# A change to a kernel

A Trainium2 kernel in Tile. Each change is traced through the code before it is run; then its result is given, and at the end why.

## The inputs

The reference program's inputs, by name, type and shape:

~~~text
x: float32 [8, 256, 512]
ctx_2048: float32 [8, 256, 512]
L0_xattn_Wh: float32 [4, 128, 128]
L0_xattn_wg_w: float32 [512, 512]
L0_xattn_wo_w: float32 [512, 512]
L0_xattn_gn_gamma: float32 [512]
L0_xattn_gn_beta: float32 [512]
L0_ffn_w1: float32 [1408, 512]
L0_ffn_w2: float32 [512, 1408]
L0_ffn_w3: float32 [1408, 512]
L1_xattn_Wi: float32 [1536, 16]
L1_xattn_bi: float32 [16]
L1_xattn_Wf: float32 [1536, 16]
L1_xattn_bf: float32 [16]
L1_xattn_ln_scale: float32 [512]
L1_ffn_norm_w: float32 [512]
L1_ffn_gate_w: float32 [32, 512]
L1_ffn_w13: float32 [32, 512, 512]
L1_ffn_w2: float32 [32, 256, 512]
L1_ffn_shared_gate_w: float32 [512, 256]
L1_ffn_shared_up_w: float32 [512, 256]
L1_ffn_shared_down_w: float32 [256, 512]
~~~

## The kernel

This version passes the check below. Parts that the changes do not touch are left out, as marked.

~~~python
import math
from contextlib import ExitStack
import numpy as np
import concourse.bass as bass
import concourse.tile as tile
from concourse import mybir
from concourse._compat import with_exitstack
from concourse.masks import make_identity, make_upper_triangular
F32 = mybir.dt.float32
BF16 = mybir.dt.bfloat16
I32 = mybir.dt.int32
U32 = mybir.dt.uint32
AF = mybir.ActivationFunctionType
ALU = mybir.AluOpType
AX = mybir.AxisListType
PSUM = bass.MemoryType.PSUM
DRAM = bass.MemoryType.DRAM
P = 128
D = 512
KD = D // P
B = 8
S = 256
T = B * S
NT = T // P
CH = 512
NCH = T // CH
H0 = 4
HD0 = 128
FF = 1408
NF = FF // P
H1 = 16
HD1 = 32
E = 32
TOPK = 4
CAP = 2 * T * TOPK // E
NJ = CAP // P
SLOTS = [448] + [384] * 2 + [352] * 3 + [320] * 6 + [288] * 7 + [256] * 6 + [240] * 4 + [224] * 3
BLOCKS = [[min(P, n - a) for a in range(0, n, P)] for n in SLOTS]
FULL = [n // P for n in SLOTS]
REST = [NJ - n for n in FULL]
FI = 256
MAGIC = 12582912.0
class Ctx:
    pass
def layernorm(g, out, x, eps):
    nc = g.nc
    st = g.small.tile([P, 6], F32, tag="st", name="st")
    nc.vector.bn_stats(st, x)
    mv = g.small.tile([P, 2], F32, tag="mv", name="mv")
    nc.vector.bn_aggr(mv, st)
    sd = g.small.tile([P, 1], F32, tag="sd", name="sd")
    nc.scalar.activation(sd, mv[:, 1:2], AF.Sqrt, bias=eps)
    rs = g.small.tile([P, 1], F32, tag="rs", name="rs")
    nc.vector.reciprocal(rs, sd)
    nc.vector.tensor_scalar(out, x, mv[:, 0:1], rs, ALU.subtract, ALU.mult)
def rsqrt(g, x, n):
    nc = g.nc
    r = g.small.tile([P, n], F32, tag="rsq", name="rsq")
    t = g.small.tile([P, n], F32, tag="rsqt", name="rsqt")
    ri = r.bitcast(I32)
    nc.vector.tensor_scalar(ri, x.bitcast(I32), 1, None, ALU.arith_shift_right)
    nc.vector.tensor_scalar(ri, ri, -1, 0x5F3759DF, ALU.mult, ALU.add)
    for n in range(3):
        nc.vector.tensor_mul(t, r, r)
        nc.vector.scalar_tensor_tensor(t, t, -0.5, x, ALU.mult, ALU.mult)
        nc.vector.scalar_tensor_tensor(r, t, 1.5, r, ALU.add, ALU.mult)
        yield r
def norm_stats(g, mv, x):
    st = g.small.tile([P, 6], F32, tag="st", name="st")
    g.nc.vector.bn_stats(st, x)
    g.nc.vector.bn_aggr(mv, st)
def transpose_blocks(g, pool, src, n, dtype, ident, tag):
    pt = pool.tile([P, n, P], dtype, tag=tag, name="pt")
    for k in range(n):
        g.nc.tensor.transpose(pt[:, k, :], src[:, k * P : (k + 1) * P], ident)
    return pt
def setup(g, ctx, tc):
    nc = g.nc
    g.const = const = ctx.enter_context(tc.tile_pool(name="const", bufs=1, reuse_waits="tile"))
    g.small = ctx.enter_context(tc.tile_pool(name="small", bufs=4, reuse_waits="tile"))
    xp = ctx.enter_context(tc.tile_pool(name="resid", bufs=1, reuse_waits="tile"))
    g.X = [xp.tile([P, D], F32, tag=f"x{i}", name=f"x{i}") for i in range(NT)]
    g.ident = const.tile([P, P], F32, tag="ident", name="ident")
    make_identity(nc, g.ident)
    g.identb = const.tile([P, P], BF16, tag="identb", name="identb")
    nc.vector.tensor_copy(g.identb, g.ident)
    g.ones = const.tile([P, S], F32, tag="ones", name="ones")
    nc.vector.memset(g.ones, 1.0)
    g.eps = {}
    for n, v in (("ln", 1e-5), ("gn", 1e-3), ("n", 1e-6 * math.sqrt(1e-6)), ("magic", MAGIC), ("-magic", -MAGIC)):
        t = const.tile([P, 1], F32, tag=f"eps_{n}", name=f"eps_{n}")
        nc.vector.memset(t, v)
        g.eps[n] = t
class TernaryWeights:
    COLS = 1536
    def __init__(self, g, pool, stage, ps):
        self.g, self.stage, self.ps = g, stage, ps
        g.wq, g.iw = [], g.const.tile([P, 3], F32, tag="iw", name="iw")
        self.pieces, self.sc = [], []
        for n, (src, kb, cols) in enumerate(((g.w1T, KD, FF), (g.w3T, KD, FF), (g.w2T, NF, D))):
            g.wq.append(pool.tile([P, kb, cols], BF16, tag=f"wq{n}", name=f"wq{n}"))
# ... lines 102 to 104 left out
            self.sc.append(g.const.tile([P, 1], F32, tag=f"wsc{n}", name=f"wsc{n}"))
        self.part = stage.tile([P, 3, KD], F32, tag="wpart", name="wpart", bufs=1)
# ... lines 107 to 110 left out
    def load(self, n, src, a, z, cols):
        w = self.stage.tile([P, self.COLS], F32, tag="wst", name="wst", bufs=2)[:, : (z - a) * cols]
        self.g.nc.sync.dma_start(
            out=w.rearrange("p (k f) -> p k f", f=cols), in_=src.rearrange("(k p) f -> p k f", p=P)[:, a:z]
        )
        return w
    def add(self):
        if self.to_add:
            piece, m = self.to_add.pop(0)
            w = self.load(*piece)
            self.g.nc.scalar.activation(w, w, AF.Abs, accum_out=self.part[:, piece[0], m : m + 1])
    def scale(self, n):
        nc, g = self.g.nc, self.g
        tot = self.ps.tile([P, KD], F32, tag="t", name="wtot", bufs=1)
        nc.tensor.matmul(tot, lhsT=g.ones[:, :P], rhs=self.part[:, n], start=True, stop=True)
        mean = g.small.tile([P, 1], F32, tag="wmean", name="wmean")
        nc.vector.tensor_reduce(mean, tot, AX.X, ALU.add)
        nc.vector.tensor_scalar(mean, mean, 1.0 / (D * FF), 1e-5, ALU.mult, ALU.max)
        nc.vector.reciprocal(self.sc[n], mean)
        nc.vector.reciprocal(g.iw[:, n : n + 1], self.sc[n])
# ... lines 131 to 145 left out
def layer0_attention(g, tc, cp, qpool):
    nc = g.nc
    g.fin = qpool
    g.mv = qpool.tile([P, NT, 2], F32, tag="mv16", name="mv16")
    g.rs = qpool.tile([P, NT], F32, tag="rs16", name="rs16")
    g.begun = []
    with ExitStack() as ctx:
        wp = ctx.enter_context(tc.tile_pool(name="a0w", bufs=1, reuse_waits="tile"))
        work = ctx.enter_context(tc.tile_pool(name="a0work", bufs=2, reuse_waits="tile"))
        ps = ctx.enter_context(tc.tile_pool(name="a0ps", bufs=1, space=PSUM, reuse_waits="tile"))
        Wh = wp.tile([P, H0, HD0], F32, tag="Wh", name="Wh")
        nc.sync.dma_start(out=Wh, in_=g.Wh.rearrange("h d e -> d h e"))
        g.ctxT = [cp.tile([P, KD, CH], F32, tag=f"ctxT{c}", name=f"ctxT{c}") for c in range(NCH)]
# ... lines 159 to 165 left out
        wg = wp.tile([P, KD, D], F32, tag="wg", name="wg")
        nc.sync.dma_start(out=wg, in_=g.wg.rearrange("(k p) f -> p k f", p=P))
        dec = wp.tile([P, H0, S + P], F32, tag="dec", name="dec")
        nc.sync.dma_start(out=dec, in_=g.decay)
        gam = wp.tile([P, D], F32, tag="gam", name="gam")
        nc.sync.dma_start(out=gam, in_=g.gamma.partition_broadcast(P))
        bet = wp.tile([P, D], F32, tag="bet", name="bet")
        nc.sync.dma_start(out=bet, in_=g.beta.partition_broadcast(P))
        wo = wp.tile([P, KD, D], F32, tag="wo", name="wo")
        nc.sync.dma_start(out=wo, in_=g.wo.rearrange("(k p) f -> p k f", p=P))
        xnT = [wp.tile([P, KD, CH], F32, tag=f"xnT{c}", name=f"xnT{c}") for c in range(NCH)]
        AT = [dec[:, h, :] for h in range(H0)]
        ternary = TernaryWeights(g, qpool, work, ps)
        WhT = work.tile([P, H0, HD0], F32, tag="wyT", name="WhT")
        nc.scalar.copy(WhT, transpose_blocks(g, ps, Wh.rearrange("p h e -> p (h e)"), H0, F32, g.ident, "t"))
        pG = ps.tile([P, H0, HD0], F32, tag="pv", name="pG")
        for h in range(H0):
            nc.tensor.matmul(pG[:, h], lhsT=WhT[:, h], rhs=WhT[:, h], start=True, stop=True)
        G = wp.tile([P, H0, HD0], F32, tag="G", name="G")
        nc.scalar.copy(G, pG)
        V = {}
        def values(b, j):
            c, o = divmod(b * S + j * P, CH)
            pv = ps.tile([P, D], F32, tag="pv", name="pv")
            for h in range(H0):
                nc.tensor.matmul(
                    pv[:, h * HD0 : (h + 1) * HD0], lhsT=g.ctxT[c][:, h, o : o + P], rhs=Wh[:, h, :],
                    start=True, stop=True,
                )
            vj = work.tile([P, D], F32, tag=f"v{j}", name=f"v{j}")
            nc.scalar.copy(vj, pv)
            V.setdefault(b, []).append(vj)
        zero = work.tile([P, S + P], BF16, tag="zero", name="zero", bufs=1)
        nc.vector.memset(zero, 0.0)
        sums = [ps.tile([P, S + P], F32, tag=f"s{h}", name=f"s{h}") for h in range(H0)]
        for h in range(H0):
            nc.tensor.matmul(sums[h], lhsT=zero[:, :P], rhs=zero, start=True, stop=False)
        def stats(i):
            mv = g.small.tile([P, 2], F32, tag="mv", name="mv")
            norm_stats(g, mv, g.X[i])
            sd = g.small.tile([P, 1], F32, tag="sd", name="sd")
            nc.scalar.activation(sd, mv[:, 1:2], AF.Sqrt, bias=g.eps["ln"])
            return mv, sd
        def normed(i, mv, sd):
            nc.vector.reciprocal(sd, sd)
            xn = work.tile([P, D], F32, tag="y", name="xn")
            nc.vector.tensor_scalar(xn, g.X[i], mv[:, 0:1], sd, ALU.subtract, ALU.mult)
            c, o = divmod(i * P, CH)
            nc.scalar.copy(xnT[c][:, :, o : o + P], transpose_blocks(g, ps, xn, KD, F32, g.ident, "t"))
        def queries(c, h):
            pq = ps.tile([P, CH], F32, tag="pq", name="pq", bufs=2)
            nc.tensor.matmul(pq, lhsT=G[:, h, :], rhs=xnT[c][:, h, :], start=True, stop=True)
            q = work.tile([P, CH], F32, tag="wy", name="q")
            nc.vector.tensor_copy(q, pq)
            return q
        def scores(c, h, q):
            for o in range(0, CH, S):
                last = c == NCH - 1 and o == CH - S
                k = g.ctxT[c][:, h, o : o + S]
                nc.tensor.matmul(sums[h][:, :S], lhsT=k[:, :P], rhs=q[:, o : o + S], start=False, stop=False)
                nc.tensor.matmul(sums[h][:, S:], lhsT=k[:, P:], rhs=q[:, o + P : o + S], start=False, stop=last)
        of, q = {0: stats(0)}, {}
# ... lines 228 to 240 left out
        def gate(i):
            c, o = divmod(i * P, CH)
            pw = ps.tile([P, D], F32, tag="pq", name="pw", bufs=2)
            for k in range(KD):
                nc.tensor.matmul(
                    pw, lhsT=xnT[c][:, k, o : o + P], rhs=wg[:, k, :], start=k == 0, stop=k == KD - 1
                )
            return pw
# ... lines 249 to 253 left out
        def centered(i):
            raw = work.tile([P, D], F32, tag="raw", name="raw")
            nc.sync.dma_start(out=raw, in_=g.ctx[i * P : (i + 1) * P, :])
            by_head = raw.rearrange("p (h d) -> p h d", d=HD1)
            mean = g.small.tile([P, H1], F32, tag="mean", name="mean")
            nc.vector.tensor_reduce(mean, by_head, AX.X, ALU.add)
            nc.vector.tensor_scalar(mean, mean, 1.0 / HD1, None, ALU.mult)
            nc.gpsimd.tensor_sub(by_head, by_head, mean.unsqueeze(2).to_broadcast([P, H1, HD1]))
            nc.gpsimd.memset(by_head[:, :, HD1 - 1 :], 1.0)
            nc.gpsimd.dma_start(out=g.vc_d[i * P : (i + 1) * P, :], in_=raw)
        def attended(i):
            b, j = divmod(i, 2)
            v = V[b]
            po = ps.tile([P, D], F32, tag=f"s{j}", name="po")
# ... lines 268 to 274 left out
            y = work.tile([P, D], F32, tag="y", name="y")
# ... lines 276 to 279 left out
        def gated(pw, y):
            wy = work.tile([P, D], F32, tag="wy", name="wy")
            nc.vector.scalar_tensor_tensor(wy, pw, 0.0, y, ALU.max, ALU.mult)
            return wy
        def turned(wy):
            wyT = work.tile([P, KD, P], F32, tag="wyT", name="wyT")
            nc.scalar.copy(wyT, transpose_blocks(g, ps, wy, KD, F32, g.ident, "t"))
            return wyT
        def output(i, wyT):
            pz = ps.tile([P, D], F32, tag=f"s{2 + i % 2}", name="pz")
            for k in range(KD):
                nc.tensor.matmul(pz, lhsT=wyT[:, k, :], rhs=wo[:, k, :], start=k == 0, stop=k == KD - 1)
            nc.vector.tensor_add(g.X[i], pz, g.X[i])
            norm_stats(g, g.mv[:, i, :], g.X[i])
# ... lines 294 to 316 left out
def quantize(g, out, tmp, x):
    nc = g.nc
    am = g.small.tile([P, 1], F32, tag="am", name="am")
    nc.vector.tensor_reduce(am, x, AX.X, ALU.max, apply_absolute_value=True)
    inv = g.small.tile([P, 1], F32, tag="qi", name="qi")
    nc.vector.tensor_scalar(inv, am, 1e-5, 1.0 / 127.0, ALU.max, ALU.mult)
    sc = g.small.tile([P, 1], F32, tag="qs", name="qs")
    nc.vector.reciprocal(sc, inv)
    nc.scalar.activation(tmp, x, AF.Identity, bias=g.eps["magic"], scale=sc)
    nc.vector.tensor_scalar(out, tmp, MAGIC, 127.0, ALU.subtract, ALU.min)
    return inv
def ffn_input(g, work, i):
# ... lines 329 to 333 left out
    xn = work.tile([P, D], F32, tag="y", name="xn")
    nc.vector.tensor_scalar(xn, g.X[i], g.mv[:, i, 0:1], g.rs[:, i : i + 1], ALU.subtract, ALU.mult)
    xq = work.tile([P, D], BF16, tag="xq", name="xq")
    ix = quantize(g, xq, xn, xn)
    s13 = g.fin.tile([P, 2], F32, tag="s13", name="s13", bufs=4)
    nc.vector.tensor_scalar(s13, g.iw[:, :2], ix, None, ALU.mult)
    return xq, s13
def ffn_turned(g, ps, xq, s13):
    pt = transpose_blocks(g, ps, xq, KD, BF16, g.identb, "t")
    xqT = g.fin.tile([P, KD, P], BF16, tag="xqT", name="xqT", bufs=3)
    g.nc.scalar.copy(xqT, pt)
    return xqT, s13[:, 0:1], s13[:, 1:2]
def layer0_ffn(g, tc):
# ... lines 347 to 349 left out
    with tc.tile_pool(name="f0work", bufs=2, reuse_waits="tile") as work, tc.tile_pool(name="f0ps", bufs=2, space=PSUM, reuse_waits="tile") as ps:
        def hidden(i, xqT, s1, s3):
            h = work.tile([P, FF], F32, tag="h", name="h")
            for a, z in chunks:
                p1 = ps.tile([P, 512], F32, tag="p1", name="p1")
                p3 = ps.tile([P, 512], F32, tag="p3", name="p3")
# ... lines 356 to 360 left out
                sg = work.tile([P, 512], F32, tag="sg", name="sg")
# ... lines 362 to 365 left out
            hq = work.tile([P, FF], BF16, tag="hq", name="hq", bufs=3)
            ih = quantize(g, hq, h, h)
            s2 = work.tile([P, 1], F32, tag="s2", name="s2", bufs=4)
            nc.vector.tensor_mul(s2, ih, g.iw[:, 2:3])
            return hq, s2
        def output(i, hq, s2):
            hqT = work.tile([P, NF, P], BF16, tag="hqT", name="hqT")
            for a in range(0, NF, 8):
                n = min(8, NF - a)
                pt = transpose_blocks(g, ps, hq[:, a * P :], n, BF16, g.identb, "t")
                nc.scalar.copy(hqT[:, a : a + n, :], pt)
            py = ps.tile([P, D], F32, tag="py", name="py")
            for f in range(NF):
                nc.tensor.matmul(py, lhsT=hqT[:, f, :], rhs=w2[:, f, :], start=f == 0, stop=f == NF - 1)
            nc.vector.scalar_tensor_tensor(g.X[i], py, s2, g.X[i], ALU.mult, ALU.add)
# ... lines 381 to 388 left out
def split3(nc, pool, x, name):
    parts = [pool.tile(x.shape, BF16, tag=f"{name}{n}", name=f"{name}{n}") for n in range(3)]
    rest = x
    for n, part in enumerate(parts):
        nc.vector.tensor_copy(part, rest)
        if n < 2:
            r = pool.tile(x.shape, F32, tag=f"{name}r{n}", name=f"{name}r{n}")
            nc.vector.tensor_sub(r, rest, part)
            rest = r
    return parts
def layer1_attention(g, tc):
    nc = g.nc
    HG = 4
    with ExitStack() as ctx:
        dr = ctx.enter_context(tc.tile_pool(name="a1dram", bufs=1, space=DRAM))
        wp = ctx.enter_context(tc.tile_pool(name="a1w", bufs=1, reuse_waits="tile"))
        qT = g.qT
        gw, nw = g.early
        lns = wp.tile([P, D], F32, tag="lns", name="lns")
        nc.gpsimd.dma_start(out=lns, in_=g.ln_scale.partition_broadcast(P))
        bif = wp.tile([P, 2], F32, tag="bif", name="bif")
        nc.gpsimd.dma_start(out=bif, in_=g.bif)
        W = wp.tile([P, 3 * KD, 2 * H1], F32, tag="Wif", name="Wif")
        nc.gpsimd.dma_start(out=W[:, :, :H1], in_=g.Wi.rearrange("(k p) h -> p k h", p=P))
        nc.gpsimd.dma_start(out=W[:, :, H1:], in_=g.Wf.rearrange("(k p) h -> p k h", p=P))
        Wkv = wp.tile([P, KD, 2 * H1], F32, tag="Wkv", name="Wkv")
        nc.vector.tensor_add(Wkv, W[:, KD : 2 * KD, :], W[:, 2 * KD :, :])
        late = wp.tile([P, P], F32, tag="late", name="late")
# ... lines 417 to 420 left out
        lateb = wp.tile([P, P], BF16, tag="lateb", name="lateb")
        nc.vector.tensor_copy(lateb, late)
        KR = 3 * HG + 3
        head = wp.tile([P, HG], F32, tag="head", name="head")
# ... lines 425 to 430 left out
        left = [wp.tile([P, KD, S], BF16, tag=f"left{n}", name=f"left{n}") for n in range(2)]
# ... lines 432 to 434 left out
        right = [wp.tile([P, KD, HG, S], BF16, tag=f"right{n}", name=f"right{n}") for n in range(2)]
# ... lines 436 to 438 left out
        parts_d = dr.tile([2, 3, P, S], BF16, tag="parts_d", name="parts_d")
        turn = wp.tile([P, HG, HD1 + 1], F32, tag="turn", name="turn")
# ... lines 441 to 444 left out
        em = wp.tile([P, 2, P], F32, tag="em", name="em")
        with tc.tile_pool(name="a1ps1", bufs=2, space=PSUM, reuse_waits="tile") as ps, tc.tile_pool(name="a1front", bufs=2, reuse_waits="tile") as work, tc.tile_pool(name="a1gate", bufs=1, reuse_waits="tile") as gp:
            pg = ps.tile([P, CH], F32, tag="pg", name="pg", bufs=1)
# ... lines 448 to 453 left out
            for c in range(NCH):
                for o in range(0, CH, P):
                    i = (c * CH + o) // P
                    xn = work.tile([P, D], F32, tag="xn", name="xn")
# ... lines 458 to 465 left out
            gs = gp.tile([P, CH], F32, tag="gs", name="gs")
            nc.vector.tensor_copy(gs, pg)
            gates = []
            for n in range(2):
                pT = ps.tile([P, S], F32, tag=f"gate{n}", name=f"gate{n}", bufs=1)
                for u in range(2):
                    pick = gp.tile([P, P], F32, tag=f"pick{n}{u}", name=f"pick{n}{u}")
# ... lines 473 to 479 left out
            fg = gp.tile([P, S], F32, tag="fg", name="fg")
            nc.vector.tensor_scalar(fg, gates[1], bif[:, 1:2], None, ALU.add)
            af = gp.tile([P, S], F32, tag="af", name="af")
# ... lines 483 to 485 left out
            lf = gp.tile([P, S], F32, tag="lf", name="lf")
            nc.vector.scalar_tensor_tensor(lf, fg, 0.0, af, ALU.min, ALU.subtract)
            F = gp.tile([P, S], F32, tag="F", name="F")
            nc.vector.tensor_tensor_scan(F, g.ones, lf, 0.0, ALU.mult, ALU.add)
            gg = gp.tile([P, S], F32, tag="gg", name="gg")
            nc.vector.scalar_tensor_tensor(gg, gates[0], bif[:, 0:1], F, ALU.add, ALU.subtract)
            M = gp.tile([P, S], F32, tag="M", name="M")
            nc.vector.tensor_tensor_scan(M, gg, gg, -3.0e38, ALU.max, ALU.max)
            nM = gp.tile([P, S], F32, tag="nM", name="nM")
# ... lines 495 to 498 left out
            m = gp.tile([P, S], F32, tag="m", name="m")
            nc.vector.tensor_add(m, F, M)
            pm2 = ps.tile([P, 2, P], F32, tag="gate1", name="pmT", bufs=1)
# ... lines 502 to 505 left out
        with tc.tile_pool(name="a1ps2", bufs=1, space=PSUM, reuse_waits="tile") as ps, tc.tile_pool(name="a1work", bufs=2, reuse_waits="tile") as work:
            def values(b):
                V = []
                for j in range(2):
                    v = work.tile([P, D], F32, tag=f"raw{j}", name=f"raw{j}")
# ... lines 511 to 522 left out
            def decays(b, k):
                keys, rows = left[b % 2][:, k], right[b % 2][:, k]
                xe = work.tile([P, HG, S + P], F32, tag="xe", name="xe", bufs=3)
                def part(lhsT, rhs, late, out):
                    pd = ps.tile([P, CH], F32, tag="dec", name="pd", bufs=2)
                    n = rhs.shape[-1]
                    pd = pd.rearrange("p (r s) -> p r s", s=n)
                    nc.tensor.matmul(pd, lhsT=lhsT, rhs=rhs, start=True, stop=False)
                    nc.tensor.matmul(
                        pd[:, :, :P], lhsT=g.identb, rhs=lateb.unsqueeze(1).to_broadcast([P, CH // n, P]),
                        start=False, stop=True,
                    )
                    nc.scalar.activation(out, pd, AF.Exp)
# ... lines 536 to 540 left out
            def weights(b, k, xe):
                c, o = divmod(b * S, CH)
                ct = work.tile([P, HG, S + P], F32, tag="ct", name="ct")
                for r in range(0, HG, 2):
                    pqk = ps.tile([P, 2, CH], F32, tag="pqk", name="pqk", bufs=2)
                    for h in range(2):
# ... lines 547 to 551 left out
                        nc.tensor.matmul(
                            pqk[:, h, S : S + P], lhsT=g.ctxT[c][rows, k, o + P : o + S],
                            rhs=qT[c][rows, k, o + P : o + S], start=True, stop=True,
                        )
                    nc.vector.scalar_tensor_tensor(
                        ct[:, r : r + 2, :], pqk[:, :, : S + P], 1.0 / math.sqrt(HD1), xe[:, r : r + 2, :],
                        ALU.mult, ALU.mult,
                    )
                return ct
            def heads(b, k, ct, V):
                num = ps.tile([P, S], F32, tag="num", name="num")
                for j in range(2):
                    for r in range(HG):
                        rows = slice(r * HD1, (r + 1) * HD1)
                        nc.tensor.matmul(
                            num[rows, j * P :], lhsT=V[j][:, k * P + r * HD1 : k * P + (r + 1) * HD1],
                            rhs=ct[:, r, j * S : j * P + S], start=j == 0, stop=j == 1,
                        )
                return num
            def copied(num):
                numT = work.tile([P, S], F32, tag="numT", name="numT")
                nc.scalar.copy(numT, num)
                return numT
            def back(x, hid, k):
                pt = ps.tile([P, 2, 2 * P], F32, tag="back", name="back")[:, :, : HG * (HD1 + 1)]
                for j in range(2):
                    nc.tensor.matmul(
                        pt[:, j, :], lhsT=x[:, j * P : (j + 1) * P], rhs=turn.rearrange("p r d -> p (r d)"),
                        start=True, stop=True,
                    )
                nc.scalar.copy(hid[:, :, k * HG : (k + 1) * HG, :].rearrange("p j h d -> p j (h d)"), pt)
            shape = [P, 2 * H1, HD1]
            def flat(hid):
                return hid.rearrange("p j h d -> p (j h) d")[:, :, :HD1]
            def scales(b, hid):
                nm = g.small.tile([P, 2, H1], F32, tag="nm", name="nm")
                nc.scalar.activation(nm, hid[:, :, :, HD1], AF.Abs)
                nc.vector.tensor_max(nm, nm, em[:, :, b * H1 : (b + 1) * H1])
                return nm
            def variance(var, hid, nm):
                sq = work.tile(shape, F32, tag="sq", name="sq", bufs=1)
                nc.scalar.activation(sq, flat(hid), AF.Square)
                nc.scalar.activation(nm, nm, AF.Square, bias=g.eps["n"], scale=math.sqrt(1e-6))
                nc.vector.tensor_reduce(var, sq, AX.X, ALU.add)
                nc.vector.scalar_tensor_tensor(
                    var, var, 1.0 / HD1, nm.rearrange("p j h -> p (j h)"), ALU.mult, ALU.add
                )
            def attended(b, hid, rs):
                nc.gpsimd.tensor_mul(flat(hid), flat(hid), rs.unsqueeze(2).to_broadcast(shape))
                for j in range(2):
                    i = 2 * b + j
                    hj = hid[:, j, :, :HD1]
                    x, scale = (t.rearrange("p (h d) -> p h d", d=HD1) for t in (g.X[i], lns))
                    nc.gpsimd.tensor_mul(hj, hj, scale)
                    nc.gpsimd.tensor_add(x, x, hj)
            def shifts(mv, rs):
                nb = g.small.tile([P, 2, 2], F32, tag="nb2", name="nb2")
                nc.vector.scalar_tensor_tensor(
                    nb, mv[:, :, 0].unsqueeze(1).to_broadcast([P, 2, 2]), -1.0,
                    rs.rearrange("p (n j) -> p n j", n=2), ALU.mult, ALU.mult,
                )
                nc.vector.tensor_scalar(rs[:, :2], rs[:, :2], 1.0, None, ALU.add)
                return nb
            def normed(i, rs, nb):
                j = i % 2
                yn = work.tile([P, D], F32, tag="yn", name="yn")
                for n, t in ((1, yn), (0, g.X[i])):
                    nc.scalar.activation(
                        t, g.X[i], AF.Identity, bias=nb[:, n, j : j + 1], scale=rs[:, n, j : j + 1]
                    )
                nc.gpsimd.tensor_mul(yn, yn, nw)
                nc.sync.dma_start(out=g.h_d[i * P : (i + 1) * P, :D], in_=yn)
                return yn
            def turned(i, h):
                pt = ps.tile([P, CH], F32, tag="dec", name="hT", bufs=2).rearrange("p (k t) -> p k t", k=KD)
                for k in range(KD):
                    nc.tensor.transpose(pt[:, k, :], h[:, k * P : (k + 1) * P], g.ident)
                c, o = divmod(i * P, CH)
                nc.scalar.copy(qT[c][:, :, o : o + P], pt)
# ... lines 631 to 634 left out
            NV = 2 * H1
            def tail(n, r0):
                for r in (r0 + 12, r0 + 8, r0 + 4, r0):
                    b, rest = divmod(n - end - r, KD)
                    if rest or not 0 <= b < B:
                        continue
                    if r == 0:
                        nm[b] = scales(b, hid[b])
                    if r == 1:
                        v[b] = g.small.tile([P, NV + 4], F32, tag="var", name="var")
                        variance(v[b][:, :NV], hid[b], nm.pop(b))
                        if b == 0:
                            nc.vector.memset(v[b][:, NV:], 1.0)
                    if r == 2:
                        roots[b] = rsqrt(g, v[b], NV + 4)
                        next(roots[b])
                    if r == 3:
                        next(roots[b])
                        rs = v[b] = next(roots[b])
                        if b:
                            nb[b - 1] = shifts(mv[b - 1], rs[:, NV:])
                        attended(b, hid.pop(b), rs[:, :NV])
                    if r in (5, 6):
                        if r == 5:
                            mv[b] = g.small.tile([P, 2, 2], F32, tag="mv2", name="mv2")
                        norm_stats(g, mv[b][:, r - 5], g.X[2 * b + r - 5])
                        if r == 6:
                            if b + 1 == B:
                                v[B] = g.small.tile([P, NV + 4], F32, tag="var", name="var")
                                nc.vector.memset(v[B], 1.0)
                            rt = v[b + 1][:, NV:].rearrange("p (n j) -> p n j", n=2)
                            nc.vector.tensor_scalar(rt[:, 0], mv[b][:, :, 1], 1e-5, None, ALU.add)
                            nc.vector.tensor_scalar(rt[:, 1], mv[b][:, :, 1], 1.0 + 1e-6, 1e-11, ALU.mult, ALU.add)
                            if b + 1 == B:
                                *_, v[B] = rsqrt(g, v[B], NV + 4)
                                nb[b] = shifts(mv[b], v[B][:, NV:])
                    if r in (10, 11):
                        i = 2 * b + r - 10
                        h[i] = normed(i, v[b + 1][:, NV:].rearrange("p (n j) -> p n j", n=2), nb[b])
                    if r in (12, 13):
                        turned(2 * b + r - 12, h.pop(2 * b + r - 12))
            def round_(n):
                if n < len(blocks):
                    b, k = blocks[n]
                    decay = decays(b, k)
                    next(decay)
                if 0 <= n - 3 < len(blocks):
                    b, k = blocks[n - 3]
                    if k == 0:
                        hid[b] = work.tile([P, 2, H1, HD1 + 1], F32, tag="hid", name="hid", bufs=3)
                    back(numT.pop(n - 3), hid[b], k)
                if n < len(blocks):
                    xe[n] = next(decay)
                if 0 <= n - 1 < len(blocks):
                    ct[n - 1] = weights(*blocks[n - 1], xe.pop(n - 1))
                if 0 <= n - 2 < len(blocks):
                    b, k = blocks[n - 2]
                    num[n - 2] = heads(b, k, ct.pop(n - 2), V[b])
                if n < len(blocks) and n % KD == 2 and n // KD + 1 < B:
                    V[n // KD + 1] = values(n // KD + 1)
                for r0 in range(4):
                    tail(n, r0)
                if 0 <= n - 2 < len(blocks):
                    numT[n - 2] = copied(num.pop(n - 2))
            E_ = mybir.EngineType
            with tc.manual_schedule(engines={E_.PE, E_.Activation, E_.DVE, E_.Pool}):
                for n in range(len(blocks) + 3):
                    round_(n)
            for n in range(len(blocks) + 3, len(blocks) + 17):
                round_(n)
def route(g, keep, pool, ps, lg):
    nc = g.nc
    shape = [P, NT, E]
    def new(name, shape=shape, dtype=F32, pool=pool):
        return pool.tile(shape, dtype, tag=name, name=name)
    def tile_as(name, tag):
        return pool.tile(shape, F32, tag=tag, name=name)
# ... lines 712 to 736 left out
    nc.vector.memset(onesb, 1.0)
    last = new("last", [P, E], pool=keep)
    for r in range(E):
        if r == 0 or SLOTS[r] != SLOTS[r - 1]:
            nc.gpsimd.memset(last[:, r:], float(SLOTS[r] - 1))
    mx = new("mx", [P, NT])
    by_chunk = [P, NCH, NT // NCH, E]
    chunked = mx.rearrange("p (c o) -> p c o", c=NCH)
    nc.vector.tensor_reduce(chunked, lg, AX.X, ALU.max)
    sc = new("sc")
    nc.vector.tensor_sub(
        sc.rearrange("p (c o) e -> p c o e", c=NCH), lg, chunked.unsqueeze(3).to_broadcast(by_chunk)
    )
    nc.scalar.activation(sc, sc, AF.Exp)
    sm = new("sm", [P, NT])
    nc.vector.tensor_reduce(sm, sc, AX.X, ALU.add)
    nc.vector.reciprocal(sm, sm)
    nc.vector.tensor_mul(sc, sc, sm.unsqueeze(2).to_broadcast(shape))
    top = new("top", [P, NT, 8])
    ids = new("ids", [P, NT, 8], U32)
# ... lines 757 to 761 left out
    pc = ps.tile([P, E], F32, tag="rt", name="pc", bufs=1)
# ... lines 763 to 799 left out
    before = new("before", dtype=BF16)
# ... lines 801 to 803 left out
    pp = ps.tile(shape, F32, tag="rt", name="pp", bufs=1)
# ... lines 805 to 826 left out
    pl = ps.tile([P, E, NJ], F32, tag="rt", name="pl", bufs=1)
    lists = lists.rearrange("p e j -> p (e j)")
    half = NT // 2
    for n in range(2 * TOPK):
        k, i0 = n // 2, n % 2 * half
        to_list = pool.tile([P, half, E * NJ], F32, tag=f"to_list{n % 2}", name="to_list")
# ... lines 833 to 836 left out
        for i in range(i0, i0 + half):
            to_slot = pool.tile([P, P], F32, tag=f"to_slot{i % 4}", name="to_slot")
# ... lines 839 to 847 left out
    g.tok_of = new("tok_of", [P, E, NJ], I32, keep)
    nc.vector.tensor_scalar(g.tok_of, plf, 1.0, 0.0, ALU.subtract, ALU.max)
    free = new("free", [P, E, NJ])
    nc.vector.tensor_scalar(free, plf, 0.0, None, ALU.is_equal)
    nc.vector.tensor_mul(free, free, spare.unsqueeze(1).to_broadcast([P, E, NJ]))
    g.to = new("to", [P, E, NJ], I32, keep)
    nc.vector.scalar_tensor_tensor(g.to, plf, 1.0, free, ALU.subtract, ALU.add)
    wr = tile_as("wr", "sq")
    t = tile_as("wrt", "sc")
    for k in range(TOPK):
        nc.gpsimd.tensor_mul(t if k else wr, hot[k], wk[:, :, k : k + 1].to_broadcast(shape))
        if k:
            nc.gpsimd.tensor_add(wr, wr, t)
    nc.gpsimd.dma_start(out=g.h_d[:, D:].rearrange("(i p) e -> p i e", p=P), in_=wr)
    over = new("over")
    nc.vector.tensor_tensor(over, pos0, last.unsqueeze(1).to_broadcast(shape), ALU.is_gt)
    nc.vector.tensor_mul(over, over, maskb)
    g.last = last
# ... lines 866 to 869 left out
    pa = ps.tile([P, 1], F32, tag="rt", name="pa", bufs=1)
# ... lines 871 to 873 left out
def load_early(g, pool):
    nc = g.nc
    gw = pool.tile([P, KD, E], F32, tag="gw", name="gw")
    nc.sync.dma_start(out=gw, in_=g.gate_wT.rearrange("(k p) e -> p k e", p=P))
    nw = pool.tile([P, D], F32, tag="nw", name="nw")
    nc.sync.dma_start(out=nw, in_=g.norm_w.partition_broadcast(P))
    g.early = gw, nw
def layer1_ffn(g, tc):
    nc = g.nc
    with ExitStack() as ctx:
        dr = ctx.enter_context(tc.tile_pool(name="f1dram", bufs=1, space=DRAM))
        h_d = g.h_d
        eo_d = dr.tile([sum(REST) * P, D], F32, tag="eo_d", name="eo_d")
        rp = ctx.enter_context(tc.tile_pool(name="f1route", bufs=1, reuse_waits="tile"))
        wp = ctx.enter_context(tc.tile_pool(name="f1w", bufs=2, reuse_waits="tile"))
        work = ctx.enter_context(tc.tile_pool(name="f1work", bufs=2, reuse_waits="tile"))
        def load_expert(r):
            e = nc.values_load(
                g.expert[0:1, r : r + 1], engines=(mybir.EngineType.SP,), min_val=0, max_val=E - 1,
                skip_runtime_bounds_check_because="a rank's expert is a number below E by its making",
            )
            a = wp.tile([P, KD, 2 * FI], F32, tag="w13", name="w13")
            nc.sync.dma_start(out=a, in_=g.w13[bass.ds(e, 1)].rearrange("o (k p) f -> p (o k) f", p=P))
            z = wp.tile([P, FI // P, D], F32, tag="w2", name="w2")
            nc.sync.dma_start(out=z, in_=g.w2[bass.ds(e, 1)].rearrange("o (k p) f -> p (o k) f", p=P))
            return a, z
        def glu(ps, w_g, w_u, xT, n=CH):
            act = work.tile([P, FI // P, CH], F32, tag="act", name="act")
            for m in range(FI // P):
                cols = slice(m * P, (m + 1) * P)
                pg = ps.tile([P, CH], F32, tag="gu", name="pg", bufs=3)
                pu = ps.tile([P, CH], F32, tag="gu", name="pu", bufs=3)
                for pp, w in ((pg, w_g), (pu, w_u)):
                    for k in range(KD):
                        nc.tensor.matmul(
                            pp[:, :n], lhsT=w[:, k, cols], rhs=xT[:, k, :n], start=k == 0, stop=k == KD - 1
                        )
                sg = work.tile([P, CH], F32, tag="sg", name="sg")
                nc.scalar.activation(sg[:, :n], pg[:, :n], AF.Silu)
                nc.vector.tensor_mul(act[:, m, :n], pu[:, :n], sg[:, :n])
            return act
        def down(ps, act, w, j, n=P):
            parts = P // n
            cols = D // parts
            po = ps.tile([P, D], F32, tag="po", name="po")
            for m in range(FI // P):
                for h in range(parts):
                    nc.tensor.matmul(
                        po[h * n : (h + 1) * n, :cols], lhsT=act[:, m, j * P : j * P + n],
                        rhs=w[:, m, h * cols : (h + 1) * cols], start=m == 0, stop=m == FI // P - 1,
                    )
            return [po[h * n : (h + 1) * n, :cols] for h in range(parts)]
        zero = work.tile([P, D], F32, tag="eo", name="zero", bufs=3)
        nc.gpsimd.memset(zero, 0.0)
        for j in range(NJ):
            nc.gpsimd.dma_start(out=g.out[T + j * P : T + (j + 1) * P, :], in_=zero)
        with tc.tile_pool(name="f1shared", bufs=1, reuse_waits="tile") as sp:
            sg_w = sp.tile([P, KD, FI], F32, tag="sg_w", name="sg_w")
            nc.sync.dma_start(out=sg_w, in_=g.sg_w.rearrange("(k p) f -> p k f", p=P))
            su_w = sp.tile([P, KD, FI], F32, tag="su_w", name="su_w")
            nc.sync.dma_start(out=su_w, in_=g.su_w.rearrange("(k p) f -> p k f", p=P))
            sd_w = sp.tile([P, FI // P, D], F32, tag="sd_w", name="sd_w")
            nc.sync.dma_start(out=sd_w, in_=g.sd_w.rearrange("(k p) f -> p k f", p=P))
            gw, nw = g.early
            hT = g.qT
            ps = ctx.enter_context(tc.tile_pool(name="f1ps", bufs=2, space=PSUM, reuse_waits="tile"))
            pl = ps.tile([P, CH], F32, tag="t", name="pl")
            for k in range(KD):
                for c in range(NCH):
                    nc.tensor.matmul(
                        pl[c * E : (c + 1) * E, :], lhsT=gw[:, k, :], rhs=hT[c][:, k, :], start=k == 0, stop=k == KD - 1
                    )
            lgT = work.tile([P, CH], F32, tag="sg", name="lgT")
            nc.scalar.copy(lgT, pl)
            lg = ps.tile([P, NT // NCH, NCH, E], F32, tag="rt", name="lg", bufs=1)
            for o in range(CH // P):
                nc.tensor.transpose(
                    lg[:, o].rearrange("p c e -> p (c e)"), lgT[:, o * P : (o + 1) * P], g.ident
                )
            lg = lg.rearrange("p o c e -> p c o e")
            with tc.tile_pool(name="f1rwork", bufs=1, reuse_waits="tile") as rwork:
                route(g, rp, rwork, ps, lg)
            for c in range(NCH):
                act = glu(ps, sg_w, su_w, hT[c])
                for j in range(CH // P):
                    i = c * (CH // P) + j
                    (po,) = down(ps, act, sd_w, j)
                    nc.vector.tensor_add(g.X[i], po, g.X[i])
                    nc.sync.dma_start(out=g.out[i * P : (i + 1) * P, :], in_=g.X[i])
        def fetch(r, j, n=P):
            xg = work.tile([P, D + E], F32, tag="xg", name="xg", bufs=6)
            nc.gpsimd.indirect_dma_start(
                out=xg[:n], out_offset=None, in_=h_d,
                in_offset=bass.IndirectOffsetOnAxis(ap=g.tok_of[:n, r, j : j + 1], axis=0),
            )
            return xg
        def turn(xg, xT, n=P, r=None, w=None):
            if w is not None:
                nc.vector.tensor_copy(w[:n], xg[:n, D + r : D + r + 1])
            pt = ps.tile([P, KD, P], F32, tag="t", name="pt")
            for k in range(KD):
                nc.tensor.transpose(pt[:, k, :n], xg[:n, k * P : (k + 1) * P], g.ident[:n, :n])
            nc.vector.tensor_copy(xT, pt[:, :, :n])
        def add(eo, rows):
            return nc.gpsimd.indirect_dma_start(
                out=g.out, out_offset=bass.IndirectOffsetOnAxis(ap=rows, axis=0), in_=eo, in_offset=None,
                compute_op=ALU.add,
            )
        xg, before = {}, []
        for r in range(E + 2):
# ... lines 984 to 989 left out
            xT = work.tile([P, KD, CAP], F32, tag="xT", name="xT")
            w = g.small.tile([P, NJ], F32, tag="slotw", name="slotw")
# ... lines 992 to 995 left out
            for j, n in enumerate(BLOCKS[r]):
                eo = work.tile([P, D], F32, tag="eo", name="eo", bufs=3)
# ... lines 998 to 1005 left out
                for other in before:
                    tc.add_manual_dep(
# ... lines 1008 to 1013 left out
        with tc.If(over > 0):
            for r in range(E):
                w13, w2 = load_expert(r)
                xT = work.tile([P, KD, CAP], F32, tag="xT", name="xT")
# ... lines 1018 to 1021 left out
                for n, j in enumerate(rest):
                    (po,) = down(ps, act, w2, n)
                    eo = work.tile([P, D], F32, tag="eo", name="eo", bufs=3)
# ... lines 1025 to 1028 left out
            at = work.tile(shape, F32, tag="at", name="at", bufs=1)
# ... lines 1030 to 1032 left out
            past = work.tile(shape, F32, tag="past", name="past", bufs=1)
            nc.vector.tensor_tensor(past, g.pos, g.last.unsqueeze(1).to_broadcast(shape), ALU.is_gt)
            t = work.tile(shape, F32, tag="pt", name="pt", bufs=1)
            rows = work.tile([P, NT, TOPK], I32, tag="rows", name="rows", bufs=1)
            one = work.tile([P, NT], F32, tag="one", name="one", bufs=1)
# ... lines 1038 to 1044 left out
            for i in range(NT):
                acc = work.tile([P, D], F32, tag="eo", name="acc", bufs=3)
                for k in range(TOPK):
                    x = work.tile([P, D + E], F32, tag="xg", name="x", bufs=6)
# ... lines 1049 to 1059 left out
def layers_kernel(ctx: ExitStack, tc: tile.TileContext, args):
# ... lines 1061 to 1065 left out
    dr = ctx.enter_context(tc.tile_pool(name="dram", bufs=1, space=DRAM))
    g.vc_d = dr.tile([T, D], F32, tag="vc_d", name="vc_d")
    g.h_d = dr.tile([T, D + E], F32, tag="h_d", name="h_d")
    with tc.tile_pool(name="ctxT", bufs=1, reuse_waits="tile") as cp:
        with tc.tile_pool(name="wq", bufs=1, reuse_waits="tile") as qp:
            layer0_attention(g, tc, cp, qp)
            layer0_ffn(g, tc)
        sp = ctx.enter_context(tc.tile_pool(name="f1early", bufs=1, side="right", reuse_waits="tile"))
        load_early(g, sp)
        g.qT = [sp.tile([P, KD, CH], F32, tag=f"qT{c}", name=f"qT{c}") for c in range(NCH)]
        layer1_attention(g, tc)
    layer1_ffn(g, tc)
def decay_masks():
    gam = 1.0 - 2.0 ** (-5.0 - np.arange(H0, dtype=np.float64))
    idx = np.arange(S, dtype=np.float64)
    expo = idx[None, :] - idx[:, None]
    dec = np.where(expo[None] <= 0, gam[:, None, None] ** np.minimum(expo, 0)[None], 0.0)
    dec = dec / np.sqrt(dec.sum(axis=-1))[:, None, :] / math.sqrt(HD0)
    dec = dec.transpose(2, 0, 1)
    return np.concatenate([dec[:P], dec[P:, :, P:]], axis=2).astype(np.float32)
def device_inputs(i):
    ctx = np.ascontiguousarray(i["ctx_2048"]).reshape(T, D)
    return {
# ... lines 1089 to 1102 left out
        "bif": np.stack([np.tile(i["L1_xattn_bi"], B), np.tile(i["L1_xattn_bf"], B)], axis=1),
# ... lines 1104 to 1112 left out
def kernel(**inputs):
# ... lines 1114 to 1117 left out
    for name, a in device_inputs({k: np.asarray(v) for k, v in inputs.items()}).items():
        a = np.ascontiguousarray(a)
        arrays[f"in_{name}"] = a
        args[name] = nc.dram_tensor(f"in_{name}", a.shape, mybir.dt.from_np(a.dtype), kind="ExternalInput").ap()
    args["out"] = nc.dram_tensor("out_x", (T + CAP, D), F32, kind="ExternalOutput").ap()
# ... lines 1123 to 1127 left out
~~~

## The check

Each version is built for the chip and then run in the instruction-level simulator with its race detector on. The run must end, and the outputs must be finite and agree with the reference within bounds. A version can fail by a data race, a semaphore race, a deadlock, NaN or inf, wrong values, a read of memory that it has not written, or a refusal by the build. The simulator fills memory that was never written with NaN and refuses most reads of bytes that still belong to an earlier tile. Tile gives a tile its slot at its first write; tiles of one tag take their slots in the order in which the code first writes them, while other ready work may be reordered; a deadlock over slots is found when the kernel is built.

## Change 1, to the kernel above

~~~diff
--- before.py
+++ after.py
@@ -1,5 +1,6 @@
 import math
 from contextlib import ExitStack
+from functools import partial
 import numpy as np
 import concourse.bass as bass
 import concourse.tile as tile
@@ -39,6 +40,7 @@
 FULL = [n // P for n in SLOTS]
 REST = [NJ - n for n in FULL]
 FI = 256
+EARLY = 2
 MAGIC = 12582912.0
 class Ctx:
     pass
@@ -559,7 +561,7 @@
                     )
                 return ct
             def heads(b, k, ct, V):
-                num = ps.tile([P, S], F32, tag="num", name="num")
+                num = ps.tile([P, CH], F32, tag="num", name="num")[:, :S]
                 for j in range(2):
                     for r in range(HG):
                         rows = slice(r * HD1, (r + 1) * HD1)
@@ -696,12 +698,96 @@
                     tail(n, r0)
                 if 0 <= n - 2 < len(blocks):
                     numT[n - 2] = copied(num.pop(n - 2))
+            sg_w, su_w, sd_w = g.shared
+            def pair(name):
+                return ps.tile([P, 2, CH], F32, tag="pqk", name=name, bufs=2)
+            def chunk(c):
+                both = {}
+                def shaped(tag, n, bufs=2):
+                    t = work.tile([P, HG, S + P], F32, tag=tag, name=f"s{tag}", bufs=bufs)
+                    return t.rearrange("p r s -> p (r s)")[:, : n * CH].rearrange("p (m t) -> p m t", m=n)
+                def product(m, n):
+                    if n == 0:
+                        both[m] = pair("pgu")
+                    for k in range(KD):
+                        nc.tensor.matmul(
+                            both[m][:, n], lhsT=(sg_w, su_w)[n][:, k, m * P : (m + 1) * P], rhs=qT[c][:, k, :],
+                            start=k == 0, stop=k == KD - 1,
+                        )
+                def gated(m):
+                    if m == 0:
+                        both["act"] = shaped("ct", 2)
+                    sg = shaped("xe", 1, 3)[:, 0]
+                    nc.scalar.activation(sg, both[m][:, 0], AF.Silu)
+                    nc.vector.tensor_mul(both["act"][:, m], both[m][:, 1], sg)
+                def down(j):
+                    if j:
+                        two = pair("po")
+                        po = two[:, 0], two[:, 1]
+                    else:
+                        po = ps.tile([P, CH], F32, tag="num", name="po0"), ps.tile([P, CH], F32, tag="back", name="po1")
+                    for n in range(2):
+                        o = (j + n) * P
+                        for m in range(2):
+                            nc.tensor.matmul(
+                                po[n], lhsT=both["act"][:, m, o : o + P], rhs=sd_w[:, m, :], start=m == 0, stop=m == 1
+                            )
+                    both["po", j] = po
+                def out(j):
+                    for n, po in enumerate(both["po", j]):
+                        i = c * (CH // P) + j + n
+                        nc.vector.tensor_add(g.X[i], po, g.X[i])
+                        nc.sync.dma_start(out=g.out[i * P : (i + 1) * P, :], in_=g.X[i])
+                for m in range(2):
+                    yield partial(product, m, 0), None
+                    yield partial(product, m, 1), partial(gated, m)
+                for j in (0, 2):
+                    yield partial(down, j), partial(out, j)
+            def logits():
+                pl = ps.tile([P, CH], F32, tag="dec", name="pl", bufs=2)
+                for k in range(KD):
+                    for c in range(NCH):
+                        nc.tensor.matmul(
+                            pl[c * E : (c + 1) * E, :], lhsT=gw[:, k, :], rhs=qT[c][:, k, :], start=k == 0, stop=k == KD - 1
+                        )
+                lgT = work.tile([P, D], F32, tag="yn", name="lgT")
+                nc.scalar.copy(lgT, pl)
+                return lgT
+            def logits_turned(lgT):
+                lg = ps.tile([P, CH], F32, tag="dec", name="plg", bufs=2)
+                for o in range(CH // P):
+                    nc.tensor.transpose(lg[:, o * P : (o + 1) * P], lgT[:, o * P : (o + 1) * P], g.ident)
+                nc.scalar.copy(
+                    g.lg.rearrange("p (c o) e -> p c o e", c=NCH), lg.rearrange("p (o c e) -> p c o e", o=CH // P, c=NCH)
+                )
+            pieces, late = [], []
+            for c in range(EARLY):
+                of = [(p, r) for p, r in chunk(c)]
+                pieces += [of[0]] + late[:1] + [of[1]] + late[1:] + of[2:4]
+                late = of[4:]
+            pieces += late
+            then = []
+            def filler():
+                if pieces:
+                    matmuls, rest = pieces.pop(0)
+                    matmuls()
+                    then.append(rest)
+                if len(then) > 1 or not pieces:
+                    rest = then.pop(0) if then else None
+                    if rest:
+                        rest()
             E_ = mybir.EngineType
             with tc.manual_schedule(engines={E_.PE, E_.Activation, E_.DVE, E_.Pool}):
-                for n in range(len(blocks) + 3):
+                full = len(blocks) + 3
+                for n in range(full + 14):
                     round_(n)
-            for n in range(len(blocks) + 3, len(blocks) + 17):
-                round_(n)
+                    if n >= full and n - full in (0, 1, 2, 4, 5, 8, 9, 11, 12):
+                        filler()
+                lgT = logits()
+                filler()
+                logits_turned(lgT)
+                while pieces or then:
+                    filler()
 def route(g, keep, pool, ps, lg):
     nc = g.nc
     shape = [P, NT, E]
@@ -740,13 +826,9 @@
         if r == 0 or SLOTS[r] != SLOTS[r - 1]:
             nc.gpsimd.memset(last[:, r:], float(SLOTS[r] - 1))
     mx = new("mx", [P, NT])
-    by_chunk = [P, NCH, NT // NCH, E]
-    chunked = mx.rearrange("p (c o) -> p c o", c=NCH)
-    nc.vector.tensor_reduce(chunked, lg, AX.X, ALU.max)
-    sc = new("sc")
-    nc.vector.tensor_sub(
-        sc.rearrange("p (c o) e -> p c o e", c=NCH), lg, chunked.unsqueeze(3).to_broadcast(by_chunk)
-    )
+    nc.vector.tensor_reduce(mx, lg, AX.X, ALU.max)
+    sc = lg
+    nc.vector.tensor_sub(sc, lg, mx.unsqueeze(2).to_broadcast(shape))
     nc.scalar.activation(sc, sc, AF.Exp)
     sm = new("sm", [P, NT])
     nc.vector.tensor_reduce(sm, sc, AX.X, ALU.add)
@@ -853,7 +935,7 @@
     g.to = new("to", [P, E, NJ], I32, keep)
     nc.vector.scalar_tensor_tensor(g.to, plf, 1.0, free, ALU.subtract, ALU.add)
     wr = tile_as("wr", "sq")
-    t = tile_as("wrt", "sc")
+    t = tile_as("wrt", "picked")
     for k in range(TOPK):
         nc.gpsimd.tensor_mul(t if k else wr, hot[k], wk[:, :, k : k + 1].to_broadcast(shape))
         if k:
@@ -878,6 +960,12 @@
     nw = pool.tile([P, D], F32, tag="nw", name="nw")
     nc.sync.dma_start(out=nw, in_=g.norm_w.partition_broadcast(P))
     g.early = gw, nw
+    g.shared = []
+    for name, src, kb, cols in (("sg_w", g.sg_w, KD, FI), ("su_w", g.su_w, KD, FI), ("sd_w", g.sd_w, FI // P, D)):
+        w = pool.tile([P, kb, cols], F32, tag=name, name=name)
+        nc.sync.dma_start(out=w, in_=src.rearrange("(k p) f -> p k f", p=P))
+        g.shared.append(w)
+    g.lg = pool.tile([P, NT, E], F32, tag="lg", name="lg")
 def layer1_ffn(g, tc):
     nc = g.nc
     with ExitStack() as ctx:
@@ -927,39 +1015,17 @@
         nc.gpsimd.memset(zero, 0.0)
         for j in range(NJ):
             nc.gpsimd.dma_start(out=g.out[T + j * P : T + (j + 1) * P, :], in_=zero)
-        with tc.tile_pool(name="f1shared", bufs=1, reuse_waits="tile") as sp:
-            sg_w = sp.tile([P, KD, FI], F32, tag="sg_w", name="sg_w")
-            nc.sync.dma_start(out=sg_w, in_=g.sg_w.rearrange("(k p) f -> p k f", p=P))
-            su_w = sp.tile([P, KD, FI], F32, tag="su_w", name="su_w")
-            nc.sync.dma_start(out=su_w, in_=g.su_w.rearrange("(k p) f -> p k f", p=P))
-            sd_w = sp.tile([P, FI // P, D], F32, tag="sd_w", name="sd_w")
-            nc.sync.dma_start(out=sd_w, in_=g.sd_w.rearrange("(k p) f -> p k f", p=P))
-            gw, nw = g.early
-            hT = g.qT
-            ps = ctx.enter_context(tc.tile_pool(name="f1ps", bufs=2, space=PSUM, reuse_waits="tile"))
-            pl = ps.tile([P, CH], F32, tag="t", name="pl")
-            for k in range(KD):
-                for c in range(NCH):
-                    nc.tensor.matmul(
-                        pl[c * E : (c + 1) * E, :], lhsT=gw[:, k, :], rhs=hT[c][:, k, :], start=k == 0, stop=k == KD - 1
-                    )
-            lgT = work.tile([P, CH], F32, tag="sg", name="lgT")
-            nc.scalar.copy(lgT, pl)
-            lg = ps.tile([P, NT // NCH, NCH, E], F32, tag="rt", name="lg", bufs=1)
-            for o in range(CH // P):
-                nc.tensor.transpose(
-                    lg[:, o].rearrange("p c e -> p (c e)"), lgT[:, o * P : (o + 1) * P], g.ident
-                )
-            lg = lg.rearrange("p o c e -> p c o e")
-            with tc.tile_pool(name="f1rwork", bufs=1, reuse_waits="tile") as rwork:
-                route(g, rp, rwork, ps, lg)
-            for c in range(NCH):
-                act = glu(ps, sg_w, su_w, hT[c])
-                for j in range(CH // P):
-                    i = c * (CH // P) + j
-                    (po,) = down(ps, act, sd_w, j)
-                    nc.vector.tensor_add(g.X[i], po, g.X[i])
-                    nc.sync.dma_start(out=g.out[i * P : (i + 1) * P, :], in_=g.X[i])
+        sg_w, su_w, sd_w = g.shared
+        ps = ctx.enter_context(tc.tile_pool(name="f1ps", bufs=2, space=PSUM, reuse_waits="tile"))
+        with tc.tile_pool(name="f1rwork", bufs=1, reuse_waits="tile") as rwork:
+            route(g, rp, rwork, ps, g.lg)
+        for c in range(EARLY, NCH):
+            act = glu(ps, sg_w, su_w, g.qT[c])
+            for j in range(CH // P):
+                i = c * (CH // P) + j
+                (po,) = down(ps, act, sd_w, j)
+                nc.vector.tensor_add(g.X[i], po, g.X[i])
+                nc.sync.dma_start(out=g.out[i * P : (i + 1) * P, :], in_=g.X[i])
         def fetch(r, j, n=P):
             xg = work.tile([P, D + E], F32, tag="xg", name="xg", bufs=6)
             nc.gpsimd.indirect_dma_start(
~~~

### Trace

1. The hunks, in order.
- `partial` is imported and `EARLY = 2` is added.
- `heads` takes `num` as a full [P, CH] bank and slices it to S.
- After `round_` come new closures: `chunk`, `logits`, `logits_turned` and `filler`. They use PSUM tags `pqk`, `num`, `back`, `dec` and SBUF tags `ct`, `xe`, `yn`.
- The drain rounds move inside `manual_schedule`, with fillers between them.
- `route` takes a 3-D SBUF `lg`, sets `sc = lg`, and moves `wrt` from tag `sc` to tag `picked`.
- `load_early` adds `sg_w`, `su_w`, `sd_w` and `lg`.
- `layer1_ffn` loses the `f1shared` pool and the logits, and its shared loop starts at `EARLY`.

2. PSUM space in `a1ps2`. `dec` takes 2 banks, `pqk` takes 2 × 2 = 4 ([P, 2, 512] fp32 is 4 KiB), `num` 1 and `back` 1 (2·256·4 = 2048 B). That is 8 of 8. The wider `num` is 2048 B, still one bank. `po0` and `po1` are also 2048 B each, and each matmul output is at most 512 fp32, the one-bank limit.

3. SBUF space while `a1work` is open, in bytes, with 32-byte padding.
- `X` 32768, `ctxT` 32768, `qT` 32768, `gw` + `nw` 2560.
- New tiles: 4096·3 + 2048 = 14336.
- The printed `a1w` tiles: 2048+32+1536+512+512+256+32+4096+16384+544+1024 = 26976.
- `a1work`: `raw` 8192, `xe` 18432, `ct` 12288, `numT` 2048, `hid` 12672, `sq` 4096, `yn` 4096, together 61824.
- Printed const tiles about 2080, printed small tags about 4096.

The printed sum is 210176, against about 208 KiB, which leaves about 2,700. Several `a1w` lines are left out, so the true total cannot be formed. The printed lines fit, and a refusal for space stays a residual risk.

4. Names. `late = []` rebinds the name of the `late` tile. Do the rounds need the tile afterwards? The body of `part` reads `lateb`, and its own parameter `late` is unused in the printed body. The call lines in `decays` are left out, but whatever they pass as `late` is not used. `gw`, `qT` and `g.identb` keep their meaning.

5. Round count. `len(blocks)` is taken as B·KD = 32, the setup line being left out. `full` = 35, and `range(49)` gives n = 0..48. The old loops gave 0..34 and 35..48, so the rounds are the same.

6. Inputs of the early chunks. Chunks 0 and 1 read `qT[0]`, `qT[1]` and `X[0..7]`, that is b = 0..3. `turned` for b = 3 comes at n = end + 12 + 13. With b = 7 having to finish by n = 48, end is at most 7, so b = 3 finishes by n = 32, before the first filler at n = 35. `normed` rewrites `X[i]` two rounds before `turned(i)`, so it is earlier still. These reads have their writers.

7. Piece order. Each chunk yields six pieces.
- c = 0 gives P0..P3 = products (0,0), (0,1), (1,0), (1,1). `late` is then down 0 and down 2.
- c = 1 gives P4 = c1 (0,0), P5 = c0 down 0, P6 = c1 (0,1), P7 = c0 down 2, P8 = c1 (1,0), P9 = c1 (1,1).
- `pieces += late` gives P10 = c1 down 0 and P11 = c1 down 2.

8. The filler by hand. It runs `matmuls()`, then `then.append(rest)`, and runs one old rest if `len(then) > 1 or not pieces`. So each rest runs one call late.
- F0: P0 allocates pair A; `then` = [None].
- F1: P1; None is popped.
- F2: P2 allocates pair B; gated(c0, 0) runs and A is free.
- F3: P3; None.
- F4: P4 allocates C in A's slot; gated(c0, 1) runs and B is free.
- F5: P5, c0 down 0. Both halves of its `act` were written in F2 and F4.
- F6: P6; out(c0, 0) runs.
- F7: P7 allocates D in B's slot; gated(c1, 0) runs and C is free.
- F8: P8 allocates E in C's slot; out(c0, 2) runs.

These nine calls match the nine entries (0,1,2,4,5,8,9,11,12). Every `pqk` slot is freed before its next first write, so no slot cycle appears here.

9. The calls after the rounds.
- `logits()` runs, then F9: P9's matmuls. gated(c1, 1) is appended, and the None of P8 is popped. `then` = [gated(c1, 1)].
- `logits_turned` runs.
- F10: P10 is popped and `matmuls()` runs first, which is `down(0)` of chunk 1. It reads `both["act"][:, m, o : o + P]` for m = 0 and 1, o = 0 and 128. Only after that is gated(c1, 1) popped.

Has anything written `act[:, 1]` of chunk 1 by then? Its only writer is `nc.vector.tensor_mul(both["act"][:, m], both[m][:, 1], sg)` with m = 1, traced after these matmuls. In chunk 0, P4 stood between P3 and P5 and absorbed the lag; for chunk 1 nothing stands between P9 and P10.

10. Could the scheduler repair this? Dependencies follow program order of accesses, so the later write would become a write-after-read and be held behind the matmul. PE and DVE are also under the manual schedule. The tile exists, because gated(c1, 0) wrote its m = 0 half in F7. `act` takes a `ct` slot used before by attention weights: bytes 2048..4095 still hold an old `ct` tile's values. The m = 1 matmul therefore reads bytes that this tile never wrote, on every schedule.

11. Logits layout. The transpose puts token o·128 + p on partition p, with column o·128 + c·32 + e. The view `(o c e) -> p c o e` copied into `(c o) e` gives row i = 4c + o, the token block number. `mx`, `sm` and `sc` shapes agree at [P, 16, 32]. The ScalarE read of PSUM into SBUF is legal. `picked` and its last reader are left out and are not judged.

12. The `layer1_ffn` remainder. `range(EARLY, NCH)` covers chunks 2 and 3, while `out` stores chunks 0 and 1. The weights come from `g.shared`, loaded in `load_early` before use.

13. Weighing. The read in step 9 is certain. The space margin of step 3 is only possible and would be met earlier, at build. Wrong values would be the result if stale reads were allowed, but the check refuses such a matmul's read of bytes belonging to an earlier tile. The forecast is a read of unwritten or foreign tile data in `down(0)` of chunk 1.

Verdict before the run: it reads memory that it has not written, or goes out of bounds (chance of passing: 4 in 100).

### Result

The version read memory that it had not written, or went out of bounds.

~~~text
RuntimeError: Attempt to read data for sbuf tensor sct_5635 (id: 952) accessed memory that's potentially conflicting with
  - ct_5369 (line 545, id: 918)
~~~

## Trying a fix

Steps 9 and 10 found this. `sct_5635` is the `act` of chunk 1, made by `shaped("ct", 2)`; `ct_5369` is the weights tile whose slot it took. A repair must put `gated(1)` ahead of `down(0)`; an empty piece before the final `late` does so for chunk 1 alone.

~~~diff
--- before.py
+++ after.py
@@ -766,5 +766,5 @@
                 pieces += [of[0]] + late[:1] + [of[1]] + late[1:] + of[2:4]
                 late = of[4:]
-            pieces += late
+            pieces += [(lambda: None, None)] + late
             then = []
             def filler():
~~~

Call F10 now takes the empty piece and pops `gated(1)`, so F11's `down(0)` reads both halves written. F12 runs `down(2)` and `out(0)`; one last call runs `out(2)`. The `pqk` slot for F12 was freed by `out(c0, 2)` in F8, and `num` and `back` by F6. No tile or space is added, and the nine calls between rounds are unchanged. A fault in `route`, whose lines are partly left out, remains the main risk. Chance of passing: 88 in 100.

The patched version passed the check.

The run confirms that chunk 1's `gated(1)` before its `down(0)` suffices for the check; the patched version was not run on a chip. It cures the fault: the added piece traces no instruction, and no valid overlap or part of the change is given up. Calling `then.pop(0)()` right after `logits_turned(lgT)` would be another place, by the code. The pass leaves the exact space margin unknown.

## Why change 1 failed

A read is tied only to writes traced before it, so a follow-up queued behind its consumer's matmuls cannot feed them. The check refuses most reads of bytes that still belong to an earlier tile, this matmul's among them. Before the change `glu` wrote both halves of `act` before returning it to `down`. By the code a chip would be harmed too (not run): TensorE would multiply stale attention weights into output blocks 4 and 5.

The trace in hindsight. The forecast was right. Step 9 decided it, by listing call by call which `rest` was pending when chunk 1's first `down` ran; step 10 added that no schedule could repair the order. Recounting gives 8 banks, 210176 bytes printed, 49 rounds, nine fillers in them and twelve pieces, as written.

Step 3 rested on left-out `a1w` lines, step 5 on the left-out length of `blocks`, step 6 on the left-out `end`, and step 11 left `picked` open. The result settles the space doubt, since the program was built and ran up to the read. The pass of the patched version settles `picked` as far as the simulator checks it.

To carry over. When work is fed through a queue that runs each piece's follow-up one call late, step through the end of the list and the join of the last group, where no foreign piece separates a producer's follow-up from its consumer.
